# A change to a kernel

A Trainium2 kernel in raw Bass. Each change is traced through the code before it is run; then its result is given, and at the end why.

## The inputs

From the reference program:

~~~python
kernel_name = 'mk_adaln_attn_ffn_d1_seqx_r4_2db937'
~~~

The reference program's inputs, by name, type and shape:

~~~text
x: float32 [32, 64, 1024]
cond_128: float32 [32, 128]
fside_S_0: float32 [64]
L0_cond_W0: float32 [128, 128]
L0_cond_b0: float32 [128]
L0_cond_W1: float32 [128, 128]
L0_cond_b1: float32 [128]
L0_cond_W2: float32 [128, 8]
L0_cond_b2: float32 [8]
L0_cond_weight: float32 [8, 64, 64, 1]
L0_cond_bias_k: float32 [8, 64]
L0_attn_w_attn: float32 [3072, 1024]
L0_attn_w_proj: float32 [1024, 1024]
L0_attn_adapter_wte: float32 [10, 1024]
L0_attn_gating: float32 [1]
L0_cond2_weight: float32 [64, 16, 9]
L0_cond2_c_weight: float32 [64, 128]
L0_ffn_W_base: float32 [1024, 1024]
L0_ffn_b_base: float32 [1024]
L0_ffn_W_router: float32 [8, 1024]
L0_ffn_A: float32 [8, 16, 1024]
L0_ffn_B: float32 [8, 1024, 16]
~~~

## The kernel

This version passes the check below. Parts that the changes do not touch are left out, as marked.

~~~python
from contextlib import ExitStack
import numpy as np
import concourse.bass as bass
from concourse import mybir
F32 = mybir.dt.float32
F32R = mybir.dt.float32r
U32 = mybir.dt.uint32
ALU = mybir.AluOpType
ACT = mybir.ActivationFunctionType
AX = mybir.AxisListType.X
ds = bass.ds
P = 128
NB, NC, L = 32, 64, 1024
TOK = NB * NC
HD = 32
GH = P // HD
NG = L // P
UT = 512
# ... lines 19 to 21 left out
KC = L // P
NP = NB // 2
NA = 10
NE, RANK = 8, 16
NM = 8
# ... lines 27 to 29 left out
NF = L + NE * RANK + NE
# ... lines 31 to 34 left out
Q_, K_, V_ = 0, 1, 2
DMA_RING = 1024
def wait(eng, sem, value):
    if not isinstance(value, int) or value > 0:
# ... lines 39 to 46 stand in the diff
        def sem(name):
            return ctx.enter_context(nc.semaphore(name))
        condT = sb("m_condT", [P, NB])
        w0 = sb("m_w0", [P, P])
        w1 = sb("m_w1", [P, P])
        w2 = sb("m_w2", [P, NM])
# ... lines 53 to 70 stand in the diff
        soft_exp = sem("m_soft_exp")
        att_tr = sem("m_att_tr")
# ... lines 73 to 125 stand in the diff
                act.wait_ge(mlp_mm, n + 1)
# ... lines 127 to 148 stand in the diff
            dve.wait_ge(soft_exp, 1)
            dve.reduce_sum(stat[:, 1:2], att[:], AX).then_inc(soft, 1)
            dve.wait_ge(soft, 3)
            dve.reciprocal(stat[:, 2:3], stat[:, 1:2]).then_inc(soft, 1)
# ... lines 153 to 179 stand in the diff
        wtehi_f = wtehi[:, :, :].bitcast(F32)
        cosT = sb("a_cos", [P, NC])
        sinT = sb("a_sin", [P, NC])
# ... lines 183 to 185 left out
        qr = sb("a_qr", [P, UT])
# ... lines 187 to 193 left out
        stat = sb("a_stat", [P, 2, 3, 8])
# ... lines 195 to 199 left out
        akbd = sb("a_akbd", [P, GH, NA])
        avbd = sb("a_avbd", [P, P])
        ysb = sb("a_ysb", [P, UT])
        bS, bPT, bY, bAD, bQ, bK, bV = bank[0:2], bank[2], bank[3], bank[4], bank[5], bank[6], bank[7]
# ... lines 204 to 214 stand in the diff
        rot_step = sem("a_rot_step")
        kbd_set = sem("a_kbd_set")
        vT_copied = sem("a_vT_copied")
# ... lines 218 to 247 left out
        NCONST, NCLEAR = 6, 7
        block = ctx.enter_context(nc.Block())
        def phases(eng, step, tail):
            step(0, 0)
            with eng.Fori(0, NG - 1) as g:
                for u in range(1, NU):
                    step(g, u)
                step(g + 1, 0)
            for u in range(1, NU):
                step(NG - 1, u)
            tail()
        def first(g, u):
            return isinstance(g, int) and g == 0 and u == 0
        def refill(g, u):
            return u == NU - 1 and not (isinstance(g, int) and g == NG - 1)
        @block.sync
        def _(sp):
# ... lines 265 to 278 stand in the diff
                    for x in (Q_, K_, V_):
                        sp.wait_ge(w_lo[x], g + 1)
                    sp.dma_start(wst[:], d["wqkvT"][ds(g + 1, 1)].rearrange("a p k x c -> p (a k) x c")
                                 ).then_inc(w_in, 16)
            def tail():
                store(NG - 1, NU - 1)
                sp.wait_ge(y_out, 16 * NG * NU)
            phases(sp, step, tail)
        @block.gpsimd
        def _(pool):
            for t in (kbd, vbd, aprob, avbd, akbd):
                pool.memset(t[:], 0.0).then_inc(cleared, 1)
            for t in (wtehi, wtelo):
# ... lines 292 to 299 stand in the diff
                wait(pe, aT_copied, m)
                wait(pe, pT_copied, 2 * m)
                for s in range(UP):
                    for b in range(2):
                        mm = pe.matmul(bS[s // 2][NC * b:NC * b + NC, (s % 2) * GH * NC:(s % 2 + 1) * GH * NC],
                                       qr[:, (2 * s + b) * NC:(2 * s + b + 1) * NC],
                                       kbd[:, 2 * s + b, :, :].rearrange("p h k -> p (h k)"), start=True, stop=True)
                    if s % 2:
                        mm.then_inc(scores, 1)
            def attend_ascores(m, groups):
# ... lines 310 to 317 stand in the diff
                for i in range(UP):
                    tr = pe.transpose(bS[0][:, i * P:(i + 1) * P], aprob[:, i, :, :].rearrange("p h a -> p (h a)"),
# ... lines 320 to 328 left out
            def attend_values(m, groups):
# ... lines 330 to 334 left out
                for s in range(UP):
                    if s % 2 == 0:
                        pe.wait_ge(pT_copied, 2 * m + s // 2 + 1)
                    for b in range(2):
                        for hp in range(2):
                            mm = pe.matmul(bY[2 * HD * hp:2 * HD * (hp + 1), (2 * s + b) * NC:(2 * s + b + 1) * NC],
# ... lines 341 to 343 left out
            def project(x, dst, g, u):
                pe.wait_ge(w_lo[x], g + 1)
                for c in range(KC):
                    for i, (w, z) in enumerate(split_passes(whi, wlo, zhi, zlo)):
                        mm = pe.matmul(dst[:], w[:, c, x, :], z[:, c, u * UT:(u + 1) * UT],
                                       start=(c == 0 and i == 0), stop=(c == KC - 1 and i == 2))
                mm.then_inc(mm_done[x], 1)
            def step(g, u):
# ... lines 352 to 357 left out
                wait(pe, turned[K_], n)
                project(K_, bK, g, u)
                wait(pe, turned[Q_], n)
                project(Q_, bQ, g, u)
                if att:
                    attend_transposes(n - 1)
# ... lines 364 to 369 stand in the diff
                            mm = pe.matmul(bAD[:, 0:2 * P], a[:, c, :], w[:, c, K_:V_ + 1, :].rearrange("p x c -> p (x c)"),
                                           start=(c == 0 and i == 0), stop=(c == KC - 1 and i == 2))
                    mm.then_inc(akv_mm, 1)
# ... lines 373 to 380 left out
                if u == 0:
                    pe.transpose(bAD[:, AKT:AKT + NA], akv[:, 0:P], ident[0:NA, 0:NA]).then_inc(ak_tr, 1)
# ... lines 383 to 390 left out
        def _(act):
# ... lines 392 to 394 left out
            def split_hi(x, g, n):
                act.wait_ge(w_in, 16 * g + 16)
                wait(act, mm_done[x], n)
                if x != Q_:
                    wait(act, akv_mm, g)
                act.activation(whi[:, :, x, :], wst[:, :, x, :], ACT.Copy).then_inc(w_hi[x], 1)
# ... lines 401 to 417 left out
            def step(g, u):
# ... lines 419 to 461 left out
                for b in range(2):
                    for h in range(2):
                        cp = act.activation(
                            vbd[NC * h:NC * (h + 1), :, b, :, HD * h:HD * (h + 1)],
                            bV[NC * b:NC * (b + 1), :].rearrange("p (s a h e) -> p s a h e", s=UP, a=2, h=2)[:, :, :, h, :],
                            ACT.Copy)
                cp.then_inc(vbd_set, 1)
            def tail():
                m = NG * NU - 1
# ... lines 471 to 478 stand in the diff
            dve.wait_ge(wte_hi, 1)
            dve.tensor_tensor(wtelo[:, :, 0:NA], wte[:], wtehi_f[:, :, 0:NA], ALU.subtract).then_inc(wte_lo, 1)
            def split_lo(x, g, n):
                dve.wait_ge(w_hi[x], g + 1)
                wait(dve, mm_done[x], n)
                if x != Q_:
                    wait(dve, akv_mm, g)
                dve.tensor_tensor(wlo[:, :, x, :], wst[:, :, x, :], whi_f[:, :, x, :], ALU.subtract
                                  ).then_inc(w_lo[x], 1)
# ... lines 488 to 504 left out
                def spread(t, k):
                    return stat[:, t, k, :].rearrange("p (a b) -> p a b", b=1).broadcast_to([P, 8, NC])
# ... lines 507 to 540 left out
            def step(g, u):
                n = NU * g + u
                if not first(g, u):
                    attend_softmax(n - 1)
                rotate(K_, bK, kr, n, ((kbd_set, n),), n)
                if refill(g, u):
                    split_lo(K_, g + 1, n + 1)
                rotate(Q_, bQ, qr, n, ((scores, 2 * n), (ascores, n)), n)
# ... lines 549 to 556 stand in the diff
        def sb(name, shape, dt=F32):
# ... lines 558 to 566 stand in the diff
        wflo = sb("f_wflo", [P, KC, NF], F32R)
        NST = 3
        loraB = sb("f_loraB", [P, L])
# ... lines 570 to 574 left out
        condT = sb("f_condT", [P, NB])
        cwT = sb("f_cwT", [P, NC])
        fside = sb("f_fside", [P, NC])
        ones = sb("f_ones", [P, P])
# ... lines 579 to 583 left out
        x1b = sb("f_x1b", [P, L])
        XW = PH + L + PH
        x4 = sb("f_x4", [P, 2, 2, XW])
        wst = [x4[:].rearrange("p b h t -> p (b h t)")[:, i * NF:(i + 1) * NF] for i in range(NST)]
# ... lines 588 to 590 left out
        osb = sb("f_osb", [P, L])
        lg = sb("f_lg", [P, NE])
        top = sb("f_top", [P, 8])
# ... lines 594 to 597 left out
        hwT = sb("f_hwT", [P, P])
        consts = sem("f_consts")
        cleared = sem("f_cleared")
        w_in = [sem(f"f_w_in{i}") for i in range(NST)]
        w_hi = sem("f_w_hi")
        w_lo = sem("f_w_lo")
        prods = sem("f_prods")
# ... lines 605 to 608 left out
        y_lo = sem("f_y_lo")
        x_in = sem("f_x_in")
        proj_mm = sem("f_proj_mm")
        x1_set = sem("f_x1_set")
# ... lines 613 to 619 left out
        route = sem("f_route")
        route_exp = sem("f_route_exp")
        hw_set = sem("f_hw_set")
# ... lines 623 to 625 left out
        out_set = sem("f_out_set")
        stored = sem("f_stored")
        NCONST = 8
        NX4 = 16
# ... lines 630 to 643 stand in the diff
                name, c, _, _, n = weights[i]
                wait(sp, w_lo, i - NST + 1)
                sp.dma_start(wst[i % NST][:, 0:n], d[name][c]).then_inc(w_in[i % NST], 16)
            def load_y(p):
                wait(sp, y_lo, p)
                sp.dma_start(yst[:], y_dram[ds(p, 1)].rearrange("a p k t -> p (a k) t")).then_inc(y_in, 16)
            def load_x(p):
                wait(sp, x1_set, p)
                sp.dma_start(xt[:], d["x"][ds(p * 2, 2)].rearrange("b c l -> (b c) l")).then_inc(x_in, 16)
            def spread(p):
                sp.wait_ge(x1_set, p + 1)
                wait(sp, conv_mm, 2 * p)
                if isinstance(p, int) and p == 0:
                    sp.wait_ge(w_lo, NW)
                for b in range(2):
                    for h in range(2):
                        for f in range(PH):
                            r = b * NC + h * HC
                            sp.dma_start(x4[HC * f:HC * (f + 1), b, h, PH - f:PH - f + L], x1[r:r + HC, :]
                                         ).then_inc(x4_in, 16)
            def store(p):
                sp.wait_ge(out_set, p + 1)
                sp.dma_start(out[ds(p * 2, 2)].rearrange("b c l -> (b c) l"), osb[:]).then_inc(stored, 16)
# ... lines 667 to 670 left out
            for dst, src in ((loraB, "loraB"), (toep, "toep"), (bbase, "bbase"), (ident, "ident"), (iota, "iota"),
                             (condT, "condT"), (cwT, "cwT"), (fside, "fside")):
                sp.dma_start(dst[:], d[src]).then_inc(consts, 16)
# ... lines 674 to 692 stand in the diff
            pool.wait_ge(w_lo, NW)
            pool.memset(x4[:, :, :, 0:1], 0.0).then_inc(cleared, 1)
            pool.memset(x4[:, :, :, PH + L:PH + L + 1], 0.0).then_inc(cleared, 1)
            pool.wait_ge(consts, 16 * NCONST)
            def add_bias(p):
# ... lines 698 to 704 stand in the diff
            pe.wait_ge(consts, 16 * NCONST)
# ... lines 706 to 724 stand in the diff
                for k in range(2):
                    for b in range(2):
                        for h in range(2):
                            for j in range(3):
                                t = PH * (P * k + j)
                                o = (2 * k + b) * 256 + h * P
# ... lines 731 to 770 stand in the diff
                act.wait_ge(y_in, 16 * (p + 1))
                wait(act, proj_mm, p)
                act.activation(yhi[:], yst[:], ACT.Copy).then_inc(y_hi, 1)
            def split_conv(p):
                act.wait_ge(conv_set, 2 * (p + 1))
                wait(act, ffn_mm, p)
                act.activation(chi[:], ct[:], ACT.Copy).then_inc(c_hi, 1)
            def route_and_copy(p):
                act.wait_ge(route, ROUTE_EXP + ROUTE_ALL * p)
                act.activation(rs[:, 1:2], rs[:, 0:1], ACT.Exp).then_inc(route_exp, 1)
                act.wait_ge(hw_tr, p + 1)
                wait(act, lora_mm, p)
                act.activation(hwT[:], bT[:, 0:P], ACT.Copy).then_inc(hwT_set, 1)
            for i, (_, c, hi, _, n) in enumerate(weights):
                act.wait_ge(w_in[i % NST], 16 * (i // NST + 1))
                act.activation(hi[:, c, :], wst[i % NST][:, 0:n], ACT.Copy).then_inc(w_hi, 1)
                if i == 0:
                    split_y(0)
# ... lines 789 to 800 stand in the diff
                dve.wait_ge(y_hi, p + 1)
                wait(dve, proj_mm, p)
                dve.tensor_tensor(ylo[:], yst[:], yhi[:].bitcast(F32), ALU.subtract).then_inc(y_lo, 1)
            def residual(p):
                dve.wait_ge(proj_mm, p + 1)
                dve.wait_ge(x_in, 16 * (p + 1))
                wait(dve, x1b_set, p)
                wait(dve, x4_in, 16 * NX4 * p)
                dve.tensor_tensor(x1[:], bP[:], xt[:], ALU.add).then_inc(x1_set, 1)
            def add_context(p):
                wait(dve, c_lo, p)
                for k in range(2):
                    dve.wait_ge(conv_mm, 2 * p + k + 1)
                    for b in range(2):
                        o = (2 * k + b) * 256
                        bias = ctxb[:, ds(p * P + b * NC, NC)].rearrange("p (h a o) -> p h a o", h=2, a=1)
                        for h in range(2):
                            op = dve.tensor_tensor(
                                ct[:, PH * k:PH * (k + 1), b * NC + h * HC:b * NC + (h + 1) * HC],
                                bC[:, o + h * P:o + (h + 1) * P].rearrange("p (q o) -> p q o", q=PH),
                                bias[:, h, :, :].broadcast_to([P, PH, HC]), ALU.add)
                    op.then_inc(conv_set, 1)
            def split_conv(p):
                dve.wait_ge(c_hi, p + 1)
                wait(dve, ffn_mm, p)
                dve.tensor_tensor(clo[:], ct[:], chi[:].bitcast(F32), ALU.subtract).then_inc(c_lo, 1)
            def router(p):
                base = ROUTE_ALL * p
                count = [0]
                def then(ins):
                    ins.then_inc(route, 1)
# ... lines 832 to 840 stand in the diff
                then(dve.max_index(topi[:], top[:], lg[:]))
                then(dve.tensor_copy(rs[:, 4:6], topi[:, 0:2]))
                dve.wait_ge(route_exp, p + 1)
                then(dve.tensor_scalar(rs[:, 2:3], rs[:, 1:2], 1.0, None, ALU.add))
# ... lines 845 to 847 left out
                for k in range(2):
                    then(dve.tensor_scalar(we[:, k, :], iota[:], rs[:, 4 + k:5 + k], rs[:, 6 + k:7 + k],
                                           ALU.is_equal, ALU.mult))
                then(dve.tensor_tensor(we[:, 2, :], we[:, 0, :], we[:, 1, :], ALU.add))
# ... lines 852 to 865 stand in the diff
                wait(dve, ctx_mm, i - 1)
                dve.tensor_tensor(cols, condT[:, 8 * i:8 * i + 8].rearrange("p (b a) -> p b a", a=1).broadcast_to([P, 8, NC]),
                                  cwT[:].rearrange("p (a o) -> p a o", a=1).broadcast_to([P, 8, NC]), ALU.mult
# ... lines 869 to 875 stand in the diff
                dve.wait_ge(w_hi, i + 1)
                dve.tensor_tensor(lo[:, c, :], wst[i % NST][:, 0:n], hi[:, c, :].bitcast(F32), ALU.subtract
                                  ).then_inc(w_lo, 1)
                if i == 0:
                    split_y(0)
            dve.wait_ge(ctx_set, TOK // 512)
# ... lines 882 to 901 stand in the diff
    with ExitStack() as ctx:
        with ExitStack() as front:
# ... lines 904 to 912 stand in the diff
    angle = np.outer(np.arange(NC, dtype=np.float32), theta).astype(np.float32)
    cos = np.cos(angle).astype(np.float32).T
    sin = np.sin(angle).astype(np.float32).T
    q, k = np.arange(P)[:, None] % NC, np.arange(NC)[None, :]
    return {
        "cos": np.tile(np.concatenate([cos, cos], 0), (GH, 1)),
        "sin": np.tile(np.concatenate([-sin, sin], 0), (GH, 1)),
        "mask": np.where(k <= q, 0.0, -1e30).astype(np.float32),
        "ident": np.eye(P, dtype=np.float32),
        "iota": np.tile(np.arange(NE, dtype=np.float32), (P, 1)),
    }
def layouts(v):
    w = v["L0_cond2_weight"]
    toep = np.zeros((P, 6, P), np.float32)
    for h in range(2):
        for j in range(3):
            for f in range(PH):
                for q in range(PH):
                    tap = PH * (j - 1) + f - q + TAPS // 2
                    if 0 <= tap < TAPS:
                        for gr in range(HC // CG):
                            o = h * HC + gr * CG
# ... lines 935 to 947 stand in the diff
        "wprojT": v["L0_attn_w_proj"].T.reshape(KC, P, L),
        "wffnT": last.T.reshape(2, P, PH, NF).transpose(0, 2, 1, 3).reshape(KC, P, NF),
        "loraB": v["L0_ffn_B"].transpose(0, 2, 1).reshape(NE * RANK, L),
# ... lines 951 to 968 left out
~~~

## The check

Each version is built for the chip and then run in the instruction-level simulator with its race detector on. The run must end, and the outputs must be finite and agree with the reference within bounds. A version can fail by a data race, a semaphore race, a deadlock, NaN or inf, wrong values, a read of memory that it has not written, or a refusal by the build. The simulator fills memory that was never written with NaN and refuses most reads of bytes that still belong to an earlier tile.

## Change 1, to the kernel above

~~~diff
--- before.py
+++ after.py
@@ -39,8 +39,11 @@
         eng.wait_ge(sem, value)
 def split_passes(hi_l, lo_l, hi_r, lo_r):
     return ((hi_l, hi_r), (hi_l, lo_r), (lo_l, hi_r))
-def mix_phase(nc, d, bank, zhi, zlo, zhi_f):
+def mix_phase(nc, d, bank, zhi, zlo, zhi_f, first_weights):
+    wst, whi, wlo, whi_f, w_in, w_hi, w_lo = first_weights
     NX = 4
+    NZ = 2
+    DC = 3
     with ExitStack() as ctx:
         def sb(name, shape, dt=F32):
             return ctx.enter_context(nc.sbuf_tensor(name, shape, dt))
@@ -53,18 +56,22 @@
         b0 = sb("m_b0", [P, 1])
         b1 = sb("m_b1", [P, 1])
         b2 = sb("m_b2", [1, NM])
-        ones = sb("m_ones", [1, NB])
+        biask = sb("m_biask", [NM, NC])
+        ones = sb("m_ones", [NM, P])
         ident = sb("m_ident", [NB, NB])
-        mixw = sb("m_mixw", [NM, NC, NC + 1])
+        mixw = sb("m_mixw", [P, NC // 2, NC])
         h0 = sb("m_h0", [P, NB])
         h1 = sb("m_h1", [P, NB])
         att = sb("m_att", [NB, NM])
         stat = sb("m_stat", [NB, 4])
-        attT = sb("m_attT", [NM, NB])
-        aggT = sb("m_aggT", [NC + 1, NB, NC])
-        xbuf = [sb(f"m_x{j}", [NC + 1, L]) for j in range(NX)]
+        attT = sb("m_attT", [P, NB])
+        prod = sb("m_prod", [NM, 2, 8, NC])
+        aggT = sb("m_aggT", [P, NP, 2, NC])
+        aggb = sb("m_aggb", [P, TOK])
+        xbuf = [sb(f"m_x{j}", [P, L]) for j in range(NX)]
+        zt = [sb(f"m_z{j}", [P, KC, P]) for j in range(NZ)]
         consts = sem("m_consts")
-        ones_set = sem("m_ones_set")
+        cleared = sem("m_cleared")
         mlp_mm = sem("m_mlp_mm")
         mlp_act = sem("m_mlp_act")
         soft = sem("m_soft")
@@ -73,53 +80,77 @@
         att_copied = sem("m_att_copied")
         agg_mm = sem("m_agg_mm")
         agg_copied = sem("m_agg_copied")
+        prods = sem("m_prods")
+        aggb_mm = sem("m_aggb_mm")
+        aggb_copied = sem("m_aggb_copied")
         x_in = [sem(f"m_x_in{j}") for j in range(NX)]
         z_mm = [sem(f"m_z_mm{j}") for j in range(NX)]
+        z_sum = [sem(f"m_z_sum{j}") for j in range(NX)]
         z_hi = [sem(f"m_z_hi{j}") for j in range(NX)]
-        z_lo = [sem(f"m_z_lo{j}") for j in range(NX)]
-        NCONST = 9
+        z_lo_dve = [sem(f"m_z_lo_dve{j}") for j in range(NX)]
+        z_lo_pool = [sem(f"m_z_lo_pool{j}") for j in range(NX)]
+        NCONST = 11
+        agg_psum, aggb_psum = bank[4:6], (bank[6], bank[7])
         block = ctx.enter_context(nc.Block())
         @block.sync
         def _(sp):
-            for dst, src in ((condT, "condT"), (w0, "W0"), (w1, "W1"), (w2, "W2"), (b0, "b0"), (b1, "b1"),
-                             (b2, "b2"), (mixw, "mixw")):
+            for dst, src in ((condT, "condT"), (w0, "W0"), (b0, "b0"), (w1, "W1"), (b1, "b1"), (w2, "W2"),
+                             (b2, "b2"), (biask, "biask")):
                 sp.dma_start(dst[:], d[src]).then_inc(consts, 16)
+            for q in range(2):
+                sp.dma_start(mixw[64 * q:64 * q + NM, :, :], d["mixw"][:, 32 * q:32 * q + 32, :]).then_inc(consts, 16)
             sp.dma_start(ident[:], d["ident"][0:NB, 0:NB]).then_inc(consts, 16)
-            for j in range(NX):
-                sp.dma_start(xbuf[j][0:NC, :], d["x"][j]).then_inc(x_in[j], 16)
-            with sp.Fori(1, NB // NX) as it:
+            for j in range(2):
+                sp.dma_start(xbuf[j][:], d["x"][2 * j:2 * j + 2].rearrange("b c l -> (b c) l")).then_inc(x_in[j], 16)
+            sp.dma_start(wst[:], d["wqkvT"][0]).then_inc(w_in, 16)
+            for j in range(2, NX):
+                sp.dma_start(xbuf[j][:], d["x"][2 * j:2 * j + 2].rearrange("b c l -> (b c) l")).then_inc(x_in[j], 16)
+            with sp.Fori(1, NP // NX) as it:
                 for j in range(NX):
                     sp.wait_ge(z_mm[j], it)
-                    sp.dma_start(xbuf[j][0:NC, :], d["x"][ds(it * NX + j, 1)].rearrange("a c l -> (a c) l")
+                    sp.dma_start(xbuf[j][:], d["x"][ds((it * NX + j) * 2, 2)].rearrange("b c l -> (b c) l")
                                  ).then_inc(x_in[j], 16)
         @block.tensor
         def _(pe):
             pe.wait_ge(consts, 16 * NCONST)
-            pe.wait_ge(ones_set, 1 + NX)
+            pe.wait_ge(cleared, 2)
             pe.matmul(bank[0][:, 0:NB], w0[:], condT[:], start=True, stop=True).then_inc(mlp_mm, 1)
             pe.wait_ge(mlp_act, 1)
             pe.matmul(bank[0][:, 64:64 + NB], w1[:], h0[:], start=True, stop=True).then_inc(mlp_mm, 1)
             pe.wait_ge(mlp_act, 2)
             pe.matmul(bank[0][0:NB, 128:128 + NM], h1[:], w2[:], start=True, stop=False)
-            pe.matmul(bank[0][0:NB, 128:128 + NM], ones[:], b2[:], start=False, stop=True).then_inc(mlp_mm, 1)
+            pe.matmul(bank[0][0:NB, 128:128 + NM], ones[0:1, 0:NB], b2[:], start=False, stop=True).then_inc(mlp_mm, 1)
             pe.wait_ge(soft, 5)
             pe.transpose(bank[1][0:NM, 0:NB], att[:], ident[:]).then_inc(att_tr, 1)
-            pe.wait_ge(att_copied, 1)
+            pe.wait_ge(att_copied, 2)
             for o in range(NC):
-                mm = pe.matmul(bank[4 + o // 16][0:NC + 1, (o % 16) * NB:(o % 16 + 1) * NB], mixw[:, o, :], attT[:],
-                               start=True, stop=True)
-                if o % 16 == 15:
+                cols = slice((o % 32) * NP, (o % 32 + 1) * NP)
+                for b in range(2):
+                    mm = pe.matmul(agg_psum[o // 32][NC * b:NC * (b + 1), cols], mixw[64 * (o // 32):64 * (o // 32) + NM, o % 32, :],
+                                   attT[64 * (o // 32):64 * (o // 32) + NM, b:NB:2],
+                                   start=True, stop=True)
+                if o % 32 == 31:
                     mm.then_inc(agg_mm, 1)
+            for i in range(TOK // 512):
+                pe.wait_ge(prods, i + 1)
+                wait(pe, aggb_copied, i - 1)
+                pe.matmul(aggb_psum[i % 2][:], ones[:], prod[:, i % 2, :, :].rearrange("p b o -> p (b o)"),
+                          start=True, stop=True).then_inc(aggb_mm, 1)
             pe.wait_ge(agg_copied, 4)
-            with pe.Fori(0, NB // NX) as it:
+            pe.wait_ge(aggb_copied, 4)
+            with pe.Fori(0, NP // NX) as it:
                 for j in range(NX):
                     pe.wait_ge(x_in[j], 16 * it + 16)
-                    pe.wait_ge(z_lo[j], it)
+                    pe.wait_ge(z_sum[j], it)
                     for c in range(KC):
-                        mm = pe.matmul(bank[j][:, c * NC:(c + 1) * NC], xbuf[j][:, c * P:(c + 1) * P],
-                                       aggT[:, ds(it * NX + j, 1), :].rearrange("p a o -> p (a o)"),
+                        mm = pe.matmul(bank[2 * j + c // 4][:, (c % 4) * P:(c % 4 + 1) * P],
+                                       xbuf[j][:, c * P:(c + 1) * P],
+                                       aggT[:, ds(it * NX + j, 1), :, :].rearrange("p a b o -> p (a b o)"),
                                        start=True, stop=True)
                     mm.then_inc(z_mm[j], 1)
+        def agg_copy(copy, q, b):
+            return copy(aggT[NC * b:NC * (b + 1), :, b, 32 * q:32 * q + 32].rearrange("p b o -> p o b"),
+                        agg_psum[q][NC * b:NC * (b + 1), :].rearrange("p (o b) -> p o b", b=NP))
         @block.scalar
         def _(act):
             for n, (h, b) in enumerate(((h0, b0), (h1, b1))):
@@ -127,22 +158,36 @@
                 act.activation(h[:], bank[0][:, 64 * n:64 * n + NB], ACT.Gelu, bias=b[:, 0:1]).then_inc(mlp_act, 1)
             act.wait_ge(soft, 2)
             act.activation(att[:], att[:], ACT.Exp).then_inc(soft_exp, 1)
-            for q in range(0, 4, 2):
-                act.wait_ge(agg_mm, q + 1)
-                act.activation(aggT[:, :, 16 * q:16 * q + 16].rearrange("p b o -> p o b"),
-                               bank[4 + q][0:NC + 1, :].rearrange("p (o b) -> p o b", b=NB), ACT.Copy
-                               ).then_inc(agg_copied, 1)
-            with act.Fori(0, NB // NX) as it:
+            act.wait_ge(agg_mm, 1)
+            act.wait_ge(cleared, 3)
+            for b in range(2):
+                agg_copy(lambda o, i: act.activation(o, i, ACT.Copy), 0, b).then_inc(agg_copied, 1)
+            for i in range(1, TOK // 512, 2):
+                act.wait_ge(aggb_mm, i + 1)
+                act.activation(aggb[:, 512 * i:512 * (i + 1)], aggb_psum[1][:], ACT.Copy).then_inc(aggb_copied, 1)
+            for x in (K_, Q_, V_):
+                act.wait_ge(w_in, 16)
+                act.activation(whi[:, :, x, :], wst[:, :, x, :], ACT.Copy).then_inc(w_hi[x], 1)
+            with act.Fori(0, NP // NX) as it:
                 for j in range(NX):
-                    act.wait_ge(z_mm[j], it + 1)
-                    act.activation(zhi[:, :, ds((it * NX + j) * NC, NC)],
-                                   bank[j][:, :].rearrange("p (c t) -> p c t", t=NC), ACT.Copy).then_inc(z_hi[j], 1)
+                    act.wait_ge(z_sum[j], it + 1)
+                    act.activation(zhi[:, :, ds((it * NX + j) * P, P)], zt[j % NZ][:], ACT.Copy).then_inc(z_hi[j], 1)
+        def z_lo(eng, it, j, c0, c1):
+            cols = ds((it * NX + j) * P, P)
+            return eng.tensor_tensor(zlo[:, c0:c1, cols], zt[j % NZ][:, c0:c1, :], zhi_f[:, c0:c1, cols], ALU.subtract)
+        @block.gpsimd
+        def _(pool):
+            pool.memset(aggT[:], 0.0).then_inc(cleared, 1)
+            with pool.Fori(0, NP // NX) as it:
+                for j in range(NX):
+                    pool.wait_ge(z_hi[j], it + 1)
+                    z_lo(pool, it, j, DC, KC).then_inc(z_lo_pool[j], 1)
         @block.vector
         def _(dve):
-            dve.memset(ones[:], 1.0).then_inc(ones_set, 1)
-            for j in range(NX):
-                dve.memset(xbuf[j][NC:NC + 1, :], 1.0).then_inc(ones_set, 1)
+            dve.memset(ones[:], 1.0).then_inc(cleared, 1)
+            dve.memset(stat[:], 0.0).then_inc(cleared, 1)
             dve.wait_ge(mlp_mm, 3)
+            dve.wait_ge(cleared, 3)
             dve.reduce_max(stat[:, 0:1], bank[0][0:NB, 128:128 + NM], AX).then_inc(soft, 1)
             dve.wait_ge(soft, 1)
             dve.tensor_scalar(att[:], bank[0][0:NB, 128:128 + NM], stat[:, 0:1], None, ALU.subtract).then_inc(soft, 1)
@@ -153,27 +198,52 @@
             dve.wait_ge(soft, 4)
             dve.tensor_scalar(att[:], att[:], stat[:, 2:3], None, ALU.mult).then_inc(soft, 1)
             dve.wait_ge(att_tr, 1)
-            dve.tensor_copy(attT[:], bank[1][0:NM, 0:NB]).then_inc(att_copied, 1)
-            for q in range(1, 4, 2):
-                dve.wait_ge(agg_mm, q + 1)
-                dve.tensor_copy(aggT[:, :, 16 * q:16 * q + 16].rearrange("p b o -> p o b"),
-                                bank[4 + q][0:NC + 1, :].rearrange("p (o b) -> p o b", b=NB)).then_inc(agg_copied, 1)
-            with dve.Fori(0, NB // NX) as it:
+            for q in range(2):
+                dve.tensor_copy(attT[64 * q:64 * q + NM, :], bank[1][0:NM, 0:NB]).then_inc(att_copied, 1)
+            dve.wait_ge(att_copied, 2)
+            for i in range(TOK // 512):
+                if i == 2:
+                    dve.wait_ge(agg_mm, 2)
+                    for b in range(2):
+                        agg_copy(dve.tensor_copy, 1, b).then_inc(agg_copied, 1)
+                wait(dve, aggb_mm, i - 1)
+                dve.tensor_tensor(prod[:, i % 2, :, :],
+                                  attT[0:NM, 8 * i:8 * i + 8].rearrange("p (b a) -> p b a", a=1).broadcast_to([NM, 8, NC]),
+                                  biask[:].rearrange("p (a o) -> p a o", a=1).broadcast_to([NM, 8, NC]), ALU.mult
+                                  ).then_inc(prods, 1)
+                if i % 2 == 0:
+                    dve.wait_ge(aggb_mm, i + 1)
+                    dve.tensor_copy(aggb[:, 512 * i:512 * (i + 1)], aggb_psum[0][:]).then_inc(aggb_copied, 1)
+            dve.wait_ge(aggb_copied, TOK // 512)
+            for x in (K_, Q_, V_):
+                dve.wait_ge(w_hi[x], 1)
+                dve.tensor_tensor(wlo[:, :, x, :], wst[:, :, x, :], whi_f[:, :, x, :], ALU.subtract
+                                  ).then_inc(w_lo[x], 1)
+            with dve.Fori(0, NP // NX) as it:
                 for j in range(NX):
-                    dve.wait_ge(z_hi[j], it + 1)
-                    cols = ds((it * NX + j) * NC, NC)
-                    dve.tensor_tensor(zlo[:, :, cols], bank[j][:, :].rearrange("p (c t) -> p c t", t=NC),
-                                      zhi_f[:, :, cols], ALU.subtract).then_inc(z_lo[j], 1)
-def attention_phase(nc, d, bank, zhi, zlo, y_dram):
+                    dve.wait_ge(z_mm[j], it + 1)
+                    k, turn = (j - NZ, it + 1) if j >= NZ else (j - NZ + NX, it)
+                    dve.wait_ge(z_lo_pool[k], turn)
+                    dve.wait_ge(z_lo_dve[k], turn)
+                    for half in range(2):
+                        z = dve.tensor_tensor(
+                            zt[j % NZ][:, 4 * half:4 * half + 4, :],
+                            bank[2 * j + half][:].rearrange("p (c t) -> p c t", t=P),
+                            aggb[:, ds((it * NX + j) * P, P)].rearrange("p (a t) -> p a t", a=1).broadcast_to([P, 4, P]),
+                            ALU.add)
+                    z.then_inc(z_sum[j], 1)
+                    if j >= 1:
+                        dve.wait_ge(z_hi[j - 1], it + 1)
+                        z_lo(dve, it, j - 1, 0, DC).then_inc(z_lo_dve[j - 1], 1)
+                dve.wait_ge(z_hi[NX - 1], it + 1)
+                z_lo(dve, it, NX - 1, 0, DC).then_inc(z_lo_dve[NX - 1], 1)
+def attention_phase(nc, d, bank, zhi, zlo, y_dram, weights):
+    wst, whi, wlo, whi_f, w_in, w_hi, w_lo = weights
     with ExitStack() as ctx:
         def sb(name, shape, dt=F32):
             return ctx.enter_context(nc.sbuf_tensor(name, shape, dt))
         def sem(name):
             return ctx.enter_context(nc.semaphore(name))
-        wst = sb("a_wst", [P, KC, 3, P])
-        whi = sb("a_whi", [P, KC, 3, P], F32R)
-        wlo = sb("a_wlo", [P, KC, 3, P], F32R)
-        whi_f = whi[:, :, :, :].bitcast(F32)
         wte = sb("a_wte", [P, KC, NA])
         wtehi = sb("a_wtehi", [P, KC, P], F32R)
         wtelo = sb("a_wtelo", [P, KC, P], F32R)
@@ -204,11 +274,8 @@
         AKT = 2 * P
         consts = sem("a_consts")
         cleared = sem("a_cleared")
-        w_in = sem("a_w_in")
         wte_hi = sem("a_wte_hi")
         wte_lo = sem("a_wte_lo")
-        w_hi = {Q_: sem("a_wq_hi"), K_: sem("a_wk_hi"), V_: sem("a_wv_hi")}
-        w_lo = {Q_: sem("a_wq_lo"), K_: sem("a_wk_lo"), V_: sem("a_wv_lo")}
         mm_done = {Q_: sem("a_q_mm"), K_: sem("a_k_mm"), V_: sem("a_v_mm")}
         turned = {Q_: sem("a_q_turned"), K_: sem("a_k_turned")}
         rotated = {Q_: sem("a_q_rotated"), K_: sem("a_k_rotated")}
@@ -265,14 +332,11 @@
             for dst, src in ((wte, "wteT"), (cosT, "cos"), (sinT, "sin"), (mask, "mask"), (ident, "ident"),
                              (gate, "gate")):
                 sp.dma_start(dst[:], d[src]).then_inc(consts, 16)
-            sp.dma_start(wst[:], d["wqkvT"][0]).then_inc(w_in, 16)
             def store(g, u):
                 sp.wait_ge(y_copied, NU * g + u + 1)
                 sp.dma_start(y_dram[u * UP:(u + 1) * UP, :, ds(g, 1), :].rearrange("i p a t -> p i (a t)"),
                              ysb[:].rearrange("p (i t) -> p i t", i=UP)).then_inc(y_out, 16)
             def step(g, u):
-                if u == 0 and not (isinstance(g, int) and g == NG - 1):
-                    pass
                 if not first(g, u):
                     store(*((g, u - 1) if u else (g - 1, NU - 1)))
                 if u == 1 and not (isinstance(g, int) and g == NG - 1):
@@ -292,8 +356,6 @@
                 pool.memset(t[:].bitcast(F32), 0.0).then_inc(cleared, 1)
         @block.tensor
         def _(pe):
-            pe.wait_ge(consts, 16 * NCONST)
-            pe.wait_ge(wte_lo, 1)
             def attend_scores(m):
                 pe.wait_ge(rotated[Q_], m + 1)
                 pe.wait_ge(kbd_set, m + 1)
@@ -310,8 +372,10 @@
                 wait(pe, ashifted, m)
                 pe.wait_ge(akbd_set, groups)
                 for i in range(UP):
-                    mm = pe.matmul(bAD[:, i * GH * NA:(i + 1) * GH * NA], qr[:, i * P:(i + 1) * P],
-                                   akbd[:].rearrange("p h a -> p (h a)"), start=True, stop=True)
+                    for b in range(2):
+                        mm = pe.matmul(bAD[NC * b:NC * (b + 1), i * GH * NA:(i + 1) * GH * NA],
+                                       qr[:, (2 * i + b) * NC:(2 * i + b + 1) * NC],
+                                       akbd[:].rearrange("p h a -> p (h a)"), start=True, stop=True)
                 mm.then_inc(ascores, 1)
             def attend_transposes(m):
                 pe.wait_ge(aprobs, m + 1)
@@ -364,6 +428,7 @@
                 wait(pe, vbd_set, n)
                 project(V_, bV, g, u)
                 if u == 0:
+                    pe.wait_ge(wte_lo, 1)
                     wait(pe, ashifted, n)
                     for c in range(KC):
                         for i, (a, w) in enumerate(split_passes(wtehi, wtelo, whi, wlo)):
@@ -471,8 +536,6 @@
                 attend_exp(m)
                 attend_copies(m)
                 y_copy(m)
-            for x in (K_, Q_, V_):
-                split_hi(x, 0, 0)
             phases(act, step, tail)
         @block.vector
         def _(dve):
@@ -549,8 +612,6 @@
                 if refill(g, u):
                     split_lo(Q_, g + 1, n + 1)
                     split_lo(V_, g + 1, n + 1)
-            for x in (K_, Q_, V_):
-                split_lo(x, 0, 0)
             phases(dve, step, lambda: attend_softmax(NG * NU - 1))
 def ffn_phase(nc, d, bank2, y_dram, out):
     with ExitStack() as ctx:
@@ -558,9 +619,10 @@
             return ctx.enter_context(nc.sbuf_tensor(name, shape, dt))
         def sem(name):
             return ctx.enter_context(nc.semaphore(name))
-        bP, bF, bC, bMisc = bank2
-        bR = bMisc[:, 0:512]
-        bT = bMisc[:, 512:1024]
+        bP, bF, bC, bT = bank2
+        CW = 388
+        cuts = [(512 * i, CW * i, min(CW * (i + 1), NF)) for i in range(3)]
+        HID = 512 * 2 + L - 2 * CW
         wphi = sb("f_wphi", [P, KC, L], F32R)
         wplo = sb("f_wplo", [P, KC, L], F32R)
         wfhi = sb("f_wfhi", [P, KC, NF], F32R)
@@ -630,14 +692,12 @@
         weights = [("wprojT", c, wphi, wplo, L) for c in range(KC)] + [("wffnT", c, wfhi, wflo, NF) for c in range(KC)]
         NW = len(weights)
         block = ctx.enter_context(nc.Block())
-        def phases(eng, head, step, last):
+        def phases(eng, head, step):
             head()
             with eng.Fori(0, NP - 2) as p:
-                step(p)
-            step(NP - 2)
-            last()
-        def more(p):
-            return not isinstance(p, int) or p < NP - 2
+                step(p, True, True)
+            step(NP - 2, False, True)
+            step(NP - 1, False, False)
         @block.sync
         def _(sp):
             def load_w(i):
@@ -674,19 +734,19 @@
             for i in range(NST, NW):
                 load_w(i)
             def head():
+                load_y(1)
                 spread(0)
                 load_x(1)
-                load_y(1)
-            def step(p):
-                spread(p + 1)
-                if more(p):
+                spread(1)
+            def step(p, two_ahead, one_ahead):
+                if two_ahead:
+                    load_y(p + 2)
                     load_x(p + 2)
-                    load_y(p + 2)
                 store(p)
-            def last():
-                store(NP - 1)
-                sp.wait_ge(stored, 16 * NP)
-            phases(sp, head, step, last)
+                if two_ahead:
+                    spread(p + 2)
+            phases(sp, head, step)
+            sp.wait_ge(stored, 16 * NP)
         @block.gpsimd
         def _(pool):
             pool.memset(ones[:], 1.0).then_inc(cleared, 1)
@@ -698,7 +758,10 @@
                 pool.wait_ge(x1_set, p + 1)
                 wait(pool, out_set, p)
                 pool.tensor_tensor(x1b[:], x1[:], bbase[:], ALU.add).then_inc(x1b_set, 1)
-            phases(pool, lambda: add_bias(0), lambda p: add_bias(p + 1), lambda: None)
+            def step(p, two_ahead, one_ahead):
+                if one_ahead:
+                    add_bias(p + 1)
+            phases(pool, lambda: add_bias(0), step)
         @block.tensor
         def _(pe):
             pe.wait_ge(cleared, 1)
@@ -706,19 +769,21 @@
             for i in range(TOK // 512):
                 pe.wait_ge(prods, i + 1)
                 wait(pe, ctx_set, i - 1)
-                pe.matmul(bMisc[:, (i % 2) * 512:(i % 2 + 1) * 512], ones[:], osb[:, (i % 2) * 512:(i % 2 + 1) * 512],
+                pe.matmul(bC[:, (i % 2) * 512:(i % 2 + 1) * 512], ones[:], osb[:, (i % 2) * 512:(i % 2 + 1) * 512],
                           start=True, stop=True).then_inc(ctx_mm, 1)
-            def project(p, head=False):
-                pe.wait_ge(y_lo, p + 1)
-                wait(pe, x1_set, p)
-                for c in range(KC):
+            def project(p, c0, c1, head=False):
+                if c0 == 0:
+                    pe.wait_ge(y_lo, p + 1)
+                    wait(pe, x1_set, p)
+                for c in range(c0, c1):
                     if head:
                         pe.wait_ge(w_lo, c + 1)
                     for i, (y, w) in enumerate(split_passes(yhi, ylo, wphi, wplo)):
                         for n in range(2):
                             mm = pe.matmul(bP[:, n * 512:(n + 1) * 512], y[:, c, :], w[:, c, n * 512:(n + 1) * 512],
                                            start=(c == 0 and i == 0), stop=(c == KC - 1 and i == 2))
-                mm.then_inc(proj_mm, 1)
+                if c1 == KC:
+                    mm.then_inc(proj_mm, 1)
             def convolve(p):
                 pe.wait_ge(x4_in, 16 * NX4 * (p + 1))
                 wait(pe, conv_set, 2 * p)
@@ -731,40 +796,41 @@
                                 mm = pe.matmul(bC[:, o:o + P], x4[:, b, h, t:t + PH * (P - 1) + 1:PH],
                                                toep[:, 3 * h + j, :], start=(j == 0), stop=(j == 2))
                     mm.then_inc(conv_mm, 1)
-            def last_layer(p, head=False):
+            def last_layer(p):
                 pe.wait_ge(c_lo, p + 1)
                 wait(pe, out_set, p)
-                wait(pe, hw_set, p)
                 for c in range(KC):
                     for i, (a, w) in enumerate(split_passes(chi, clo, wfhi, wflo)):
-                        for dst, n0, n1 in ((bF[:, 0:512], 0, 512), (bF[:, 512:1024], 512, 1024),
-                                            (bR[:, 0:NF - L], L, NF)):
-                            mm = pe.matmul(dst, a[:, c, :], w[:, c, n0:n1], start=(c == 0 and i == 0),
-                                           stop=(c == KC - 1 and i == 2))
+                        for at, n0, n1 in cuts:
+                            mm = pe.matmul(bF[:, at:at + n1 - n0], a[:, c, :], w[:, c, n0:n1],
+                                           start=(c == 0 and i == 0), stop=(c == KC - 1 and i == 2))
                 mm.then_inc(ffn_mm, 1)
             def low_rank(p):
                 pe.wait_ge(hw_set, p + 1)
                 wait(pe, hwT_set, p)
                 pe.transpose(bT[:, 0:P], hw[:], ident[:]).then_inc(hw_tr, 1)
                 pe.wait_ge(hwT_set, p + 1)
-                for n in range(2):
-                    mm = pe.matmul(bF[:, n * 512:(n + 1) * 512], hwT[:], loraB[:, n * 512:(n + 1) * 512],
+                for at, n0, n1 in cuts:
+                    n1 = min(n1, L)
+                    mm = pe.matmul(bF[:, at:at + n1 - n0], hwT[:], loraB[:, n0:n1],
                                    start=False, stop=True, skip_group_check=True)
                 mm.then_inc(lora_mm, 1)
             def head():
-                project(0, head=True)
+                project(0, 0, KC, head=True)
+                project(1, 0, KC)
                 pe.wait_ge(cleared, 3)
                 convolve(0)
                 pe.wait_ge(w_lo, NW)
-            def step(p):
-                project(p + 1)
+            def step(p, two_ahead, one_ahead):
                 last_layer(p)
-                convolve(p + 1)
+                if two_ahead:
+                    project(p + 2, 0, KC // 2)
                 low_rank(p)
-            def last():
-                last_layer(NP - 1)
-                low_rank(NP - 1)
-            phases(pe, head, step, last)
+                if one_ahead:
+                    convolve(p + 1)
+                if two_ahead:
+                    project(p + 2, KC // 2, KC)
+            phases(pe, head, step)
         @block.scalar
         def _(act):
             def split_y(p):
@@ -789,12 +855,13 @@
             def head():
                 split_y(1)
                 split_conv(0)
-            def step(p):
-                if more(p):
+            def step(p, two_ahead, one_ahead):
+                if two_ahead:
                     split_y(p + 2)
                 route_and_copy(p)
-                split_conv(p + 1)
-            phases(act, head, step, lambda: route_and_copy(NP - 1))
+                if one_ahead:
+                    split_conv(p + 1)
+            phases(act, head, step)
         @block.vector
         def _(dve):
             def split_y(p):
@@ -832,9 +899,9 @@
                     count[0] += 1
                     dve.wait_ge(route, base + count[0])
                 dve.wait_ge(ffn_mm, p + 1)
-                dve.tensor_copy(lg[:], bR[:, P:P + NE]).then_inc(route, 1)
+                dve.tensor_copy(lg[:], bF[:, HID + P:HID + P + NE]).then_inc(route, 1)
                 count[0] += 1
-                then(dve.max(top[:], bR[:, P:P + NE]))
+                then(dve.max(top[:], bF[:, HID + P:HID + P + NE]))
                 dve.tensor_tensor(rs[:, 0:1], top[:, 1:2], top[:, 0:1], ALU.subtract).then_inc(route, 1)
                 count[0] += 1
                 assert count[0] == ROUTE_EXP
@@ -852,14 +919,17 @@
                 assert count[0] == ROUTE_ALL
                 wait(dve, hw_tr, p)
                 dve.tensor_tensor(hw[:].rearrange("p (e r) -> p e r", r=RANK),
-                                  bR[:, 0:P].rearrange("p (e r) -> p e r", r=RANK),
+                                  bF[:, HID:HID + P].rearrange("p (e r) -> p e r", r=RANK),
                                   we[:, 2, :].rearrange("p (e a) -> p e a", a=1).broadcast_to([P, NE, RANK]),
                                   ALU.mult).then_inc(hw_set, 1)
             def finish(p):
                 dve.wait_ge(lora_mm, p + 1)
                 dve.wait_ge(x1b_set, p + 1)
                 wait(dve, stored, 16 * p)
-                dve.tensor_tensor(osb[:], bF[:], x1b[:], ALU.add).then_inc(out_set, 1)
+                dve.tensor_tensor(osb[:, 0:2 * CW].rearrange("p (a c) -> p a c", a=2),
+                                  bF[:, 0:1024].rearrange("p (a c) -> p a c", a=2)[:, :, 0:CW],
+                                  x1b[:, 0:2 * CW].rearrange("p (a c) -> p a c", a=2), ALU.add)
+                dve.tensor_tensor(osb[:, 2 * CW:L], bF[:, 1024:HID], x1b[:, 2 * CW:L], ALU.add).then_inc(out_set, 1)
             dve.wait_ge(consts, 16 * NCONST)
             for i in range(TOK // 512):
                 cols = osb[:, (i % 2) * 512:(i % 2 + 1) * 512].rearrange("p (b o) -> p b o", o=NC)
@@ -869,7 +939,7 @@
                                   ).then_inc(prods, 1)
                 dve.wait_ge(ctx_mm, i + 1)
                 dve.tensor_tensor(ctxb[:, 512 * i:512 * (i + 1)].rearrange("p (b o) -> p b o", o=NC),
-                                  bMisc[:, (i % 2) * 512:(i % 2 + 1) * 512].rearrange("p (b o) -> p b o", o=NC),
+                                  bC[:, (i % 2) * 512:(i % 2 + 1) * 512].rearrange("p (b o) -> p b o", o=NC),
                                   fside[:].rearrange("p (a o) -> p a o", a=1).broadcast_to([P, 8, NC]), ALU.add
                                   ).then_inc(ctx_set, 1)
             for i, (_, c, hi, lo, n) in enumerate(weights):
@@ -882,20 +952,20 @@
             def head():
                 residual(0)
                 split_y(1)
+                residual(1)
                 add_context(0)
                 split_conv(0)
-            def step(p):
-                residual(p + 1)
-                if more(p):
+            def step(p, two_ahead, one_ahead):
+                if two_ahead:
                     split_y(p + 2)
                 router(p)
-                add_context(p + 1)
                 finish(p)
-                split_conv(p + 1)
-            def last():
-                router(NP - 1)
-                finish(NP - 1)
-            phases(dve, head, step, last)
+                if one_ahead:
+                    add_context(p + 1)
+                    split_conv(p + 1)
+                if two_ahead:
+                    residual(p + 2)
+            phases(dve, head, step)
 ROUTE_EXP, ROUTE_ALL = 3, 12
 def build(nc, d, out):
     y_dram = nc.dram_tensor("y_scratch", (NP, P, NG, P), F32).ap()
@@ -904,9 +974,16 @@
             bank = [front.enter_context(nc.psum_tensor(f"bank{i}", [P, 512], F32)) for i in range(8)]
             zhi = front.enter_context(nc.sbuf_tensor("z_hi", [P, KC, TOK], F32R))
             zlo = front.enter_context(nc.sbuf_tensor("z_lo", [P, KC, TOK], F32R))
-            mix_phase(nc, d, bank, zhi, zlo, zhi[:, :, :].bitcast(F32))
-            attention_phase(nc, d, bank, zhi, zlo, y_dram)
-        bank2 = [ctx.enter_context(nc.psum_tensor(f"wide{i}", [P, 1024], F32)) for i in range(4)]
+            wst = front.enter_context(nc.sbuf_tensor("w_st", [P, KC, 3, P], F32))
+            whi = front.enter_context(nc.sbuf_tensor("w_hi", [P, KC, 3, P], F32R))
+            wlo = front.enter_context(nc.sbuf_tensor("w_lo", [P, KC, 3, P], F32R))
+            w_in = front.enter_context(nc.semaphore("w_in"))
+            w_his = {x: front.enter_context(nc.semaphore(f"w_hi_set{x}")) for x in (Q_, K_, V_)}
+            w_los = {x: front.enter_context(nc.semaphore(f"w_lo_set{x}")) for x in (Q_, K_, V_)}
+            weights = (wst, whi, wlo, whi[:, :, :, :].bitcast(F32), w_in, w_his, w_los)
+            mix_phase(nc, d, bank, zhi, zlo, zhi[:, :, :].bitcast(F32), weights)
+            attention_phase(nc, d, bank, zhi, zlo, y_dram, weights)
+        bank2 = [ctx.enter_context(nc.psum_tensor(f"wide{i}", [P, 512 * n], F32)) for i, n in enumerate((2, 3, 2, 1))]
         ffn_phase(nc, d, bank2, y_dram, out)
 def constants():
     theta = (1.0 / 10000.0 ** (np.arange(0, HD, 2, dtype=np.float32) / HD)).astype(np.float32)
@@ -935,13 +1012,12 @@
                             toep[f * HC + gr * CG:f * HC + (gr + 1) * CG, 3 * h + j,
                                  q * HC + gr * CG:q * HC + (gr + 1) * CG] = w[o:o + CG, :, tap].T
     last = np.concatenate([v["L0_ffn_W_base"], v["L0_ffn_A"].reshape(NE * RANK, L), v["L0_ffn_W_router"]], 0)
-    mixw = np.concatenate([v["L0_cond_weight"][..., 0], v["L0_cond_bias_k"][:, :, None]], 2)
     return {
         "x": v["x"],
         "condT": v["cond_128"].T,
         "W0": v["L0_cond_W0"], "W1": v["L0_cond_W1"], "W2": v["L0_cond_W2"],
         "b0": v["L0_cond_b0"][:, None], "b1": v["L0_cond_b1"][:, None], "b2": v["L0_cond_b2"][None],
-        "mixw": mixw,
+        "mixw": v["L0_cond_weight"][..., 0], "biask": v["L0_cond_bias_k"],
         "wqkvT": v["L0_attn_w_attn"].reshape(3, NG, P, KC, P).transpose(1, 4, 3, 0, 2),
         "wteT": v["L0_attn_adapter_wte"].reshape(NA, KC, P).transpose(2, 1, 0),
         "gate": np.broadcast_to(v["L0_attn_gating"], (P, 1)),
~~~

### Trace

1. Diff, in order.
 - `mix_phase` takes shared weights; NX now counts pairs of batches; NZ = 2, DC = 3.
 - Buffers: `mixw` [P,32,64], `attT` at partitions 0 and 64, new `biask`, `prod`, `aggT` block-diagonal, `aggb`, `zt`.
 - Semaphores: `cleared` replaces `ones_set`; `prods`, `aggb_mm`, `aggb_copied`, `z_sum`, `z_lo_dve` and `z_lo_pool` are new.
 - Mix queues: SP loads pairs and `wst`; PE builds agg in banks 4 and 5 and the bias in banks 6 and 7; ACT, Pool and DVE share copies and splits.
 - Attention: weight buffers and first splits move out; PE loses its opening waits and gains `wte_lo` before akv; ascores is cut into halves.
 - FFN: PSUM becomes 2+3+2+1 banks, `cuts` of 388, project runs two ahead, phases are reordered.
 - Build and layouts: shared weights in `front`, `mixw` and `biask` separate.

2. Space in mix. `z_hi` and `z_lo` take 65,536 bytes each; the three weight buffers take 12,288 each: 167,936. Mix adds mixw, aggT, aggb and zt at 8,192 each, xbuf 16,384, prod 4,096 and about 2,624 of small tiles: 55,872. The sum is 223,808 bytes, against 229,376 active. The Trainium skill's SBUF page subtracts a 16 KiB descriptor scratch, leaving 212,992. But `DMA_RING = 1024` suggests a smaller ring, and the unchanged FFN phase adds up to more than 212,992: weights 139,776, x4 16,512, and roughly 63,000 of other tiles. The exact limit is on a line left out, so no refusal is shown.

3. FFN PSUM. Cuts are (0,0,388), (512,388,776), (1024,776,1160); NF = 1160. HID = 1024+1024-776 = 1272, so hidden columns are 1272:1400 and router columns 1400:1408, inside bank 2 of bF. Each cut opens its own bank, so no `start` clears another group's bits. low_rank adds to 388, 388 and 248 columns after `hw_set`, by which time the DVE reads of hidden columns have completed. last_layer(p) waits `out_set` p, which follows both reads of finish(p-1). Closed.

4. FFN order. Could project(1) in the head clash with residual(0)? It waits `x1_set` 1. residual(1) needs proj_mm 2, x_in 32, x1b_set 1, x4_in 256; SP issues load_y(1), spread(0), load_x(1) before blocking in spread(1) on x1_set 2. No cycle. Middle trip p=5: project(7) needs y_lo 8, fed by load_y(7) at the top of SP's trip; convolve(6) needs spread(6), issued in trip 4; residual(7) needs x1b_set 7, whose add_bias(6) waits only out_set 6. Last trips 14 and 15 load nothing; convolve(15) uses spread(15) from trip 13. The ctx results in bC are read before `w_lo` reaches NW, which gates convolve(0). Closed.

5. Mix z loop. DVE waits `z_mm[j]` ≥ it+1, then both lo counts of the tile that last used zt[j%2]: j=0, it=0 gives k=2, turn 0; j=2 gives k=0, turn 1, already produced by DVE during j=1 and by Pool. At j=3, it=3, k=1, turn 4. PE overwrites banks 2j and 2j+1 only after `z_sum[j]` ≥ it. Pool reads only SBUF `zt`. The lo split depends on z_hi, so ACT's read is covered too. Closed.

6. Agg matmuls. K=8 at row 0 for o<32 goes to bank 4, at row 64 for o≥32 to bank 5. Do different row tiles share a bank? They do not. The column halves are partitions 0 and 64. aggT's zero blocks come from the Pool memset; both copiers have passed `cleared` 3. Closed.

7. `cleared`. Writers: `dve.memset(ones[:], 1.0).then_inc(cleared, 1)`, `dve.memset(stat[:], 0.0).then_inc(cleared, 1)`, and on Pool `pool.memset(aggT[:], 0.0).then_inc(cleared, 1)`. ACT and DVE wait 3, the full count. PE does `pe.wait_ge(cleared, 2)`. Which two increments meet it? Either ones and stat, or ones and aggT, since nothing orders Pool against DVE. PE needs only ones, which is in both sets because VectorE's queue is strict FIFO, so the bytes are safe. The wait is nonetheless one that different increments can meet, on every schedule.

8. `aggb_copied`. DVE increments for i = 0 and 2, ACT for i = 1 and 3; PE does `wait(pe, aggb_copied, i - 1)` before writing `aggb_psum[i % 2]`. At i=2 it needs ≥1: matmul 1 requires prods 2, which DVE issues after copy 0, so copy 0 is first. At i=3 it needs ≥2, intending copies 0 and 1. Matmul 2 has been issued on count 1; DVE's copy 2 follows aggb_mm 3 and precedes prods 4. So the count can be 2 from copies 0 and 2 while ACT's copy 1 is unfinished. Does another line order copy 1 before matmul 3?
 DVE at i=3 waits aggb_mm 2 only; `prods` 4 comes from DVE; nothing waits on ACT. ACT may still be in its two `agg_copy` activations, after waiting `cleared` 3. Matmul 3 may then write bank 7 while ACT reads it. This is a wait that does not cover ACT's copy 1, with a real PSUM overlap behind it; the Trainium skill's PSUM page says such a same-bank access is not arbitrated by the hardware.

9. Other shared counts. `agg_copied` 4 and the final `aggb_copied` 4 are full totals, and `consts` 16·11 covers 8+2+1 DMAs. `att_copied` comes from DVE alone. `w_in` 16 in mix precedes the attention refill at 32. The removed PE wait on consts in attention leaves ident behind `wte_lo`, whose producer waits are partly in lines left out. Nothing further is found.

10. Weighing. Values, arithmetic and the rest of the ordering hold. Step 7 gives a wait early in PE's program with interchangeable increments from two engines, independent of timing; step 8 gives a wait that does not cover ACT's copy 1, with a possible bank overlap. A race detector should meet the semaphore ambiguity first; a data race on bank 7 is the second reading. The forecast is a semaphore race.

Verdict before the run: it fails with a semaphore race (chance of passing: 17 in 100).

### Result

The version failed with a semaphore race.

~~~text
SemaphoreRace: PE (I-119) waits for semaphore $108 m_cleared >= 2, which can be met by Pool (I-424) (incremented it to 1), DVE (I-492) (incremented it to 2) and also by DVE (I-492) (incremented it to 2), DVE (I-493) (incremented it to 3): on hardware the wait may pass after either.
~~~

## Trying a fix

Step 7 found it: `m_cleared` >= 2 on PE (I-119) is met by Pool (I-424) with DVE (I-492), or by DVE I-492 and I-493. The repair counts all three increments. Step 8's wait on `aggb_copied` does not cover ACT's copy 1, so each copying engine gets its own semaphore.

~~~diff
--- before.py
+++ after.py
@@ -83,5 +83,5 @@
         prods = sem("m_prods")
         aggb_mm = sem("m_aggb_mm")
-        aggb_copied = sem("m_aggb_copied")
+        aggb_copied = [sem(f"m_aggb_copied{j}") for j in range(2)]
         x_in = [sem(f"m_x_in{j}") for j in range(NX)]
         z_mm = [sem(f"m_z_mm{j}") for j in range(NX)]
@@ -114,5 +114,5 @@
         def _(pe):
             pe.wait_ge(consts, 16 * NCONST)
-            pe.wait_ge(cleared, 2)
+            pe.wait_ge(cleared, 3)
             pe.matmul(bank[0][:, 0:NB], w0[:], condT[:], start=True, stop=True).then_inc(mlp_mm, 1)
             pe.wait_ge(mlp_act, 1)
@@ -134,9 +134,10 @@
             for i in range(TOK // 512):
                 pe.wait_ge(prods, i + 1)
-                wait(pe, aggb_copied, i - 1)
+                wait(pe, aggb_copied[i % 2], i // 2)
                 pe.matmul(aggb_psum[i % 2][:], ones[:], prod[:, i % 2, :, :].rearrange("p b o -> p (b o)"),
                           start=True, stop=True).then_inc(aggb_mm, 1)
             pe.wait_ge(agg_copied, 4)
-            pe.wait_ge(aggb_copied, 4)
+            for j in range(2):
+                pe.wait_ge(aggb_copied[j], 2)
             with pe.Fori(0, NP // NX) as it:
                 for j in range(NX):
@@ -165,5 +166,5 @@
             for i in range(1, TOK // 512, 2):
                 act.wait_ge(aggb_mm, i + 1)
-                act.activation(aggb[:, 512 * i:512 * (i + 1)], aggb_psum[1][:], ACT.Copy).then_inc(aggb_copied, 1)
+                act.activation(aggb[:, 512 * i:512 * (i + 1)], aggb_psum[1][:], ACT.Copy).then_inc(aggb_copied[1], 1)
             for x in (K_, Q_, V_):
                 act.wait_ge(w_in, 16)
@@ -214,6 +215,7 @@
                 if i % 2 == 0:
                     dve.wait_ge(aggb_mm, i + 1)
-                    dve.tensor_copy(aggb[:, 512 * i:512 * (i + 1)], aggb_psum[0][:]).then_inc(aggb_copied, 1)
-            dve.wait_ge(aggb_copied, TOK // 512)
+                    dve.tensor_copy(aggb[:, 512 * i:512 * (i + 1)], aggb_psum[0][:]).then_inc(aggb_copied[0], 1)
+            for j in range(2):
+                dve.wait_ge(aggb_copied[j], TOK // 1024)
             for x in (K_, Q_, V_):
                 dve.wait_ge(w_hi[x], 1)
~~~

Three is the full total of `cleared`, and none of its memsets waits on PE. Matmuls 2 and 3 each wait for the one copy out of their own bank, and the closing waits still count all four copies. ACT's copy 1 needs only matmuls already issued, so no cycle arises. One more semaphore is used. The remaining risk is a later fault in the attention lines left out, which the first error may have hidden. Chance of passing: 80 in 100.

The patched version passed the check.

The run confirms that the patched version builds, ends, agrees with the reference and shows no race; it was not run on a chip. The patch removes the reported ambiguity by waiting for the full total. It orders more than PE needs: the first matmul now waits for both the `aggT` and the `stat` memset, though it reads neither. The `aggb_copied` split was not tested alone. The forecast's "needs only matmuls already issued" is false: ACT's copy 1 also stands behind `act.wait_ge(cleared, 3)` and `act.wait_ge(soft, 2)`. Neither depends on matmul 2 or 3, so the finding of no cycle stands.

## Why change 1 failed

The rule is the checker's: an increment that a wait does not count is safe when ordered after the wait, or after the increments that the wait counted. Here Pool's and the `stat` increment are ordered after neither.

For this wait only the checker objects. PE needs `ones`, which both sets contain: by the Trainium skill's TensorE page VectorE's queue is strict FIFO. PE touches `aggT` only after `agg_copied` reaches 4, behind copies whose engines waited for `cleared` 3.

The trace in hindsight. The trace's forecast was right. Step 7 decided it.

False: step 4, "add_bias(6) waits only out_set 6". It also has `pool.wait_ge(x1_set, p + 1)`, so x1_set 7, from residual(6), issued in trip 4; the finding of no cycle stands. Step 5's "Pool reads only SBUF `zt`" is incomplete: Pool's `z_lo` also reads `zhi_f`, which is likewise in SBUF and is read behind `pool.wait_ge(z_hi[j], it + 1)`, so that finding stands too.

Step 2's limit, with its "roughly 63,000", and step 9's `ident` remark rested on left-out lines. The result shows that the build went through.

Step 8's second fault was not reported, so no run shows it, though by the code it could harm a chip. The patched version lacks it: `wait(pe, aggb_copied[i % 2], i // 2)` makes matmul 3 wait for ACT's own copy 1.

To carry over. When a change moves several engines' increments onto one semaphore, list for each wait below the full total every set of increments that can reach its value. Then check separately whether each set contains the write or read that the waiter relies on.
